# Neighbour mixing rewritten as broadcast multiply, reduce and in-place residual add, with scratch buffers re-aliased and output stores taken from x_all

A Trainium2 kernel in raw Bass, reviewed for correctness before it was run.

## The reference

~~~python
import numpy as np
import jax
import jax.numpy as jnp
def _softmax(x, axis=-1):
    return jax.nn.softmax(x, axis=axis)
def _gelu(x):
    return jax.nn.gelu(x, approximate=True)
def _silu(x):
    return jax.nn.silu(x)
def _sigmoid(x):
    return jax.nn.sigmoid(x)
def _layernorm(x, axis=-1, eps=1e-5):
    m = jnp.mean(x, axis=axis, keepdims=True)
    v = jnp.var(x, axis=axis, keepdims=True)
    return (x - m) / jnp.sqrt(v + eps)
def _scatter_add(tgt, idx, src, axis=0):
    return tgt.at[idx].add(src)
def _segment_sum(src, seg, n):
    return jax.ops.segment_sum(src, seg, n)
kernel_name = 'mk_adj_preln_d1_adj_128_438da9'
def setup_inputs(seed: int = 0):
    np.random.seed(seed)
    _w = jnp.asarray
    def _rec_inputs():
        import jax
        import jax.numpy as jnp
        _gk = jax.random.key(seed)
        x = 0.0002279 + 0.9999 * jax.random.normal(jax.random.fold_in(_gk, 1), (8192, 128), jnp.float32)
        _a = jax.random.bernoulli(jax.random.fold_in(_gk, 2), 0.000488281, (8192, 8192))
        adj = _a.astype(jnp.int32)
        return x, adj
    x, adj = _rec_inputs()
    def _L0_gnn_setup():
        import jax, jax.numpy as jnp
        import numpy as np
        N, D = (8192, 128)
        key = jax.random.key(seed)
        k1, k2, k3 = jax.random.split(key, 3)
        adj = jax.random.randint(k1, (N, N), 0, 2, dtype=jnp.int32)
        emb = jax.random.normal(k2, (N, D), dtype=jnp.float32)
        attn = jax.random.normal(k3, (2 * D, 1), dtype=jnp.float32)
        return {'adj': adj, 'emb': emb, 'attn': attn}
    _L0_gnn_all = _L0_gnn_setup()
    _L0_gnn_in = {k: v for k, v in _L0_gnn_all.items() if k in ('attn', )}
    del _L0_gnn_all
    return {
        "x": x,
        "adj": adj,
        "L0_gnn_attn": _L0_gnn_in["attn"],
    }
def reference(x, adj, L0_gnn_attn):
    import jax
    import jax.numpy as jnp
    def _L0_gnn_ref(adj, emb, attn):
        import jax, jax.numpy as jnp
        import numpy as np
        N, D = (8192, 128)
        d = emb.shape[1]
        s_i = emb @ attn[:d]
        s_j = emb @ attn[d:]
        e = jax.nn.leaky_relu(s_i + s_j.T, negative_slope=0.2)
        neg_inf = jnp.float32(-1000000000.0)
        e = e + jnp.where(adj > 0, jnp.float32(0.0), neg_inf)
        alpha = jax.nn.softmax(e, axis=1)
        return alpha @ emb
    h = jnp.maximum(_layernorm(x, axis=-1), 0.0)
    x = x + _L0_gnn_ref(adj, h, L0_gnn_attn)
    return x
_drawn_inputs = setup_inputs
def setup_inputs(seed=0):
    import zlib
    import numpy as np
    out = dict(_drawn_inputs(seed))
    spreads = {}
    factors = {}
    for name, (base, spread) in spreads.items():
        noise = np.random.default_rng([zlib.crc32(name.encode()), seed]).standard_normal(out[name].shape)
        drawn = base * np.exp(spread * noise) if base else spread * noise
        out[name] = jnp.asarray(drawn.astype(out[name].dtype))
    for name, factor in factors.items():
        out[name] = (out[name] * factor).astype(out[name].dtype)
    return out
~~~

## The kernel before

This version passed the check below.

Parts that the change does not touch are left out, as marked.

~~~python
import concourse.bass as bass
from concourse import mybir
from contextlib import ExitStack
def graph_attention_kernel(nc: bass.Bass, x: bass.AP, adj: bass.AP, attn: bass.AP, out: bass.AP):
    fp32, bf16, i32, fp8 = mybir.dt.float32, mybir.dt.bfloat16, mybir.dt.int32, mybir.dt.float8e3
    ALU = mybir.AluOpType
    ACT = mybir.ActivationFunctionType
    AX = mybir.AxisListType
    ds = bass.ds
    P = 128
    N, D = x.shape
    TILES = N // P
    PAIRS = TILES // 2
    HALF = N // 2
    CHUNKS = 8
    WORDS = N // CHUNKS
    BANK = 512
    BANKS = WORDS // BANK
    QUARTERS = 4
    PART = WORDS // QUARTERS
    CAND = 8 * QUARTERS
    CODES = CAND * CHUNKS
    DIGITS = CHUNKS // 2
    HALVES = 5
    SHIFTS = [3 * (c // 2) + 2 * (c % 2) for c in range(CHUNKS)]
    EACH = sum(8 ** d for d in range(DIGITS)) * WORDS
    UNIT = 11.0
    LOW = -34
    MANTISSA = 23
    INDEX = 10
    EXPONENT = 255 << MANTISSA
    FIRST = 127 + INDEX
    EMPTY = WORDS - 0.5
    SKIP = float(2 ** 20)
    COLS = D + 4
    ONE, SJ, SI, ROW = D, D + 1, D + 2, D + 3
    REC = CAND + 2
    SLOTS = 12
    OWN = 4
    SEG = 8
    SEGS = PAIRS // SEG
    DEEP = 16
    CLOSING = 3
    BODY = PAIRS - CLOSING
    DEEP_PARTS = (4, 4, 4, 4)
    DEEP_MIX = 6
    FAR = float(2 * N)
    MASKED = -1.0e9
    NOTHING = -1.0e30
    EPS = 1e-5
    CALM = 31.99
    XC = 4
    XT = TILES // XC
    RING = 3
    IDS = 4
    DC = 32
    DW = N // DC
    DB = DW // P
    LONE = 4
    EARLY = 25
    FIRST_STEP = EARLY + 1
    LAST = 1
    LONE_CAP = (64, 16)
    LONE_PARTS = (4, 1)
    PART_AT = (0, 0, 1, 2)
    SUMS = PART_AT[-1] + 1
    LONE_TILES = (slice(0, 2 * EARLY), slice(2 * EARLY, TILES))
    LONE_BUFS = 3
    DEAD = 40
    def early_parts(k):
        return [c for c in range(LONE_PARTS[0]) if PART_AT[c] == k]
    table = nc.dram_tensor("h_table", [N + 1, COLS], fp32).ap()
# ... lines 73 to 77 left out
    with ctx:
        def sb(name, shape, dt):
            return ctx.enter_context(nc.sbuf_tensor(name, shape, dt))
        def pb(name, shape, dt):
            return ctx.enter_context(nc.psum_tensor(name, shape, dt))
        def sem(name):
            return ctx.enter_context(nc.semaphore(name))
        adj_ring = sb("adj_ring", [P, HALVES, HALF], i32)
        sign_ring = sb("sign_ring", [P, 4, HALF], fp8)
        h_all = sb("h_all", [P, TILES, COLS], fp32)
        x_all = sb("x_all", [P, TILES, D], fp32)
        near = sb("near", [P, RING, SLOTS, COLS], fp32)
        near_m = sb("near_m", [P, DEEP, COLS], fp32)
        mixed = sb("mixed", [P, 2, 2, D], fp32)
        mixed_m = sb("mixed_m", [P, 2, D], fp32)
        x_m = sb("x_m", [P, D], fp32)
        extreme = sb("extreme", [P, 2], fp32)
        extreme_t = sb("extreme_t", [2, 1], fp32)
        most = sb("most", [P, 1], fp32)
        least_si = sb("least_si", [P, 1], fp32)
        wild = sb("wild", [P, TILES], fp32)
        pack_w = sb("pack_w", [P, DIGITS, P], bf16)
        place_w = sb("place_w", [P, P], bf16)
        place = sb("place", [P, WORDS], bf16)
        before = sb("before", [P, P], bf16)
# ... lines 103 to 109 left out
        half_neg = sb("half_neg", [P, 1], fp32)
        eps = sb("eps", [P, 1], fp32)
        eps_root = sb("eps_root", [P, 1], fp32)
        tile_no = sb("tile_no", [P, TILES], fp32)
        row_far = sb("row_far", [P, TILES], fp32)
        fresh = sb("fresh", [P, DC], fp32)
        top_sj = sb("top_sj", [P, 1], fp32)
        cand = sb("cand", [P, 2, 2, REC], fp32)
        cand_i = sb("cand_i", [P, 2, CAND], i32)
        codes = sb("codes", [P, 2, CAND, CHUNKS], i32)
        best = sb("best", [P, 4, OWN], fp32)
        unused = sb("unused", [P, SLOTS], fp32)
        chunk = sb("chunk", [P, SLOTS], i32)
        power = sb("power", [P, SLOTS], i32)
        offset = sb("offset", [P, SLOTS], fp32)
        near_id = sb("near_id", [P, IDS, SLOTS], i32)
        invalid = sb("invalid", [P, IDS, 4 * OWN], fp32)
        degree = sb("degree", [P, TILES, 2], fp32)
        fullest = sb("fullest", [P, 2], fp32)
# ... lines 129 to 133 left out
        flag = sb("flag", [P, 2, 2], bf16)
        key = sb("key", [P, TILES], fp32)
        one_hot = sb("one_hot", [P, 2, 2, P], fp32)
        score = sb("score", [P, 4 * OWN], fp32)
        valid_score = sb("valid_score", [P, 4 * OWN], fp32)
        leaky = sb("leaky", [P, 4 * OWN], fp32)
        top = sb("top", [P, 2], fp32)
        below = sb("below", [P, 2, 4 * OWN], fp32)
        weight = sb("weight", [P, 2, 4 * OWN], fp32)
        weight_n = sb("weight_n", [P, 4 * OWN], fp32)
        total = sb("total", [P, 2], fp32)
        inv = sb("inv", [P, 2], fp32)
        cand_m = sb("cand_m", [P, CAND], i32)
        best_m = sb("best_m", [P, DEEP], fp32)
        unused_m = sb("unused_m", [P, DEEP], fp32)
        chunk_m = sb("chunk_m", [P, DEEP], i32)
        absent_m = sb("absent_m", [P, DEEP], fp32)
        power_m = sb("power_m", [P, DEEP], i32)
        offset_m = sb("offset_m", [P, DEEP], fp32)
# ... lines 153 to 157 left out
        valid_m = sb("valid_m", [P, DEEP], fp32)
        leaky_m = sb("leaky_m", [P, DEEP], fp32)
        top_m = sb("top_m", [P, 1], fp32)
        below_m = sb("below_m", [P, DEEP], fp32)
        weight_m = sb("weight_m", [P, DEEP], fp32)
        total_m = sb("total_m", [P, 1], fp32)
        inv_m = sb("inv_m", [P, 1], fp32)
        weight_nm = sb("weight_nm", [P, DEEP], fp32)
        severe = sb("severe", [P, TILES], bf16)
        attn_b = mixed[:, 0, :, :].rearrange("p a d -> p (a d)")
        mean_row = mixed[0:1, 1, :, :].rearrange("p a d -> p (a d)")[:, 0:COLS]
        hot_flat = one_hot[:, :, :, :].rearrange("p e a k -> p (e a k)")
        stats = hot_flat[:, 0:6 * TILES].rearrange("p (t k) -> p t k", k=6)
        over, crowded, in_list, spilled, severe_1, severe_no = (
            hot_flat[:, i * TILES:(i + 1) * TILES] for i in range(6))
        above = hot_flat[:, 6 * TILES:7 * TILES]
        far_rows = hot_flat[:, 7 * TILES:8 * TILES].bitcast(i32)
        codes_flat = codes[:, :, :, :].rearrange("p a w c -> p (a w c)").bitcast(fp32)
        mean, var, gap, rstd, shift = (codes_flat[:, i * TILES:(i + 1) * TILES] for i in range(5))
        codes_m = codes[:, 0, :, :]
# ... lines 178 to 330 left out
        far_free = sem("far_free")
        dve_passed = sem("dve_passed")
        pool_passed = sem("pool_passed")
        sp_passed = sem("sp_passed")
        act_passed = sem("act_passed")
        pe_passed = sem("pe_passed")
        FIND = 16
        FLAG = 6
        SCORE = 6
        MIX = 18
        FIND_M = 13
        SCORE_M = 4
        MIX_M = 19
        SIZING = 11
        LONE_MARK = 6
        LONE_HOT = 8
        LONE_IDS = 6
        FAR_STEPS = 11
        MIXES = {p: [p - 2] for p in range(2, PAIRS)}
        block = ctx.enter_context(nc.Block())
        @block.sync
        def _(sp):
            for c in range(XC):
                sp.dma_start(x_all[:, c * XT:(c + 1) * XT, :], x_t[:, c * XT:(c + 1) * XT, :]).then_inc(x_in[c], 16)
                if c == 0:
                    sp.dma_start(attn_b[:, :], attn.rearrange("d o -> o d").broadcast_to([P, 2 * D])) \
                        .then_inc(attn_in, 16)
            def load_pair(p):
                for n in range(4 * p, 4 * p + 4):
                    if n >= HALVES:
                        sp.wait_ge(signed, n - HALVES + 1)
                    sp.dma_start(adj_ring[:, n % HALVES, :], adj_t[n // 2, :, (n % 2) * HALF:(n % 2 + 1) * HALF]) \
                        .then_inc(adj_in[n % HALVES], 16)
            def store_pair(g):
                sp.wait_ge(pair_mixed, g + 1)
                sp.dma_start(out_t[:, 2 * g:2 * g + 2, :], mixed[:, g % 2, :, :]).then_inc(stored[g % 2], 16)
            load_pair(0)
            load_pair(1)
            for p in range(2, PAIRS):
                load_pair(p)
                for g in MIXES.get(p - 2, []):
                    store_pair(g)
            for g in range(PAIRS - 4, BODY + 1):
                store_pair(g)
            sp.wait_ge(sizes_ready, 2)
            tiles = sp.value_load(far_tiles[0:1, 0:1], min_val=1, max_val=TILES)
            parts = sp.value_load(far_parts[0:1, 0:1], min_val=1, max_val=DC)
            with sp.Fori(0, tiles) as t:
                with sp.Fori(0, parts) as c:
                    sp.wait_ge(far_used, DC * t + c + 1)
                    sp.sem_inc(sp_passed, 1)
                    sp.dma_start(far_h, table[ds(c * DW + 1, DW), :].rearrange("(k q) c -> q k c", q=P)) \
                        .then_inc(far_h_in, 16)
                    sp.dma_start(far_adj, adj_t[ds(t, 1), :, ds(c * DW, DW)].rearrange("o p w -> (o p) w")) \
                        .then_inc(far_adj_in, 16)
                    sp.wait_ge(far_free, DC * t + c + 1)
                    sp.sem_inc(sp_passed, 1)
                    sp.dma_start(far_x, x_t[:, ds(t, 1), :].rearrange("p o d -> p (o d)")).then_inc(far_x_in, 16)
        @block.gpsimd
        def _(pool):
# ... lines 391 to 410 left out
            nc.gpsimd.affine_select(out=before[:, :], in_=ones[:, :], compare_op=ALU.is_gt, fill=0.0,
                                    base=0, pattern=[[1, P]], channel_multiplier=-1).then_inc(consts, 1)
            nc.gpsimd.memset(near[:, :, :, :], 0.0).then_inc(near_zeroed, 1)
            for c in range(CHUNKS):
                nc.gpsimd.memset(code_mask[:, c:c + 1], 2 ** SHIFTS[c] * WORDS + WORDS - 1)
# ... lines 416 to 434 left out
            last = slice((XC - 1) * XT, TILES)
            pool.wait_ge(scaled, 2 * XC)
            for t in range((XC - 1) * XT, TILES):
                nc.gpsimd.tensor_scalar(h_all[:, t, 0:D], x_all[:, t, :], rstd[:, t:t + 1], shift[:, t:t + 1],
# ... lines 439 to 441 left out
            for c in range(XC):
                pool.wait_ge(scores_ready, 2 * c + 2)
                pool.dma_start(table_t[:, c * XT:(c + 1) * XT, :], h_all[:, c * XT:(c + 1) * XT, :]) \
                    .then_inc(table_out, 16)
            pool.wait_ge(h_mean_ready, 2)
            pool.dma_start(table[0:1, :], mean_row).then_inc(table_out, 16)
            pool.wait_ge(table_out, 16 * (XC + 1))
            last_code = pool.to_reg(N)
            last_row = pool.to_reg(N - 1)
            pool.sem_inc(far_free, 1)
            def gather_pair(p):
                pool.wait_ge(near_id_ready, p + 1)
                if p >= RING:
                    pool.wait_ge(pair_mixed, p - RING + 1)
                for k in range(SLOTS):
                    pool.indirect_dma_start(
                        out=near[:, p % RING, k, :], out_offset=None, in_=table,
                        in_offset=bass.IndirectOffsetOnAxis(ap=near_id[:, p % IDS, k:k + 1], axis=0),
                        bounds_check=last_code, oob_is_err=False).then_inc(near_in[p % RING], 16)
            def gather_m(m, slots):
                if slots[0] == 0:
                    pool.wait_ge(id_m_ready, m + 1)
# ... lines 464 to 475 left out
            def store_m(m):
                pool.wait_ge(mixed_m_ready, m + 1)
                for e in range(2):
                    pool.wait_ge(stored[e], 16 * (m + 1) * SEG // 2)
                pool.indirect_dma_start(
                    out=out, out_offset=bass.IndirectOffsetOnAxis(ap=row_m[:, m % 2:m % 2 + 1], axis=0),
# ... lines 482 to 489 left out
            def store_lone(b):
                pool.wait_ge(lone_out_ready[b], 1)
                for e in range(2):
                    pool.wait_ge(stored[e], 16 * (((EARLY, PAIRS)[b] + 1 - e) // 2))
                pool.indirect_dma_start(
                    out=out, out_offset=bass.IndirectOffsetOnAxis(ap=lone_id[b][:, 0:1], axis=0),
                    in_=lone_out[b], in_offset=None,
                    bounds_check=last_row, oob_is_err=False).then_inc(lone_stored[b], 16)
            for p in range(PAIRS):
                gather_pair(p)
                if p >= SEG and p % SEG == DEEP_MIX:
                    store_m(p // SEG - 1)
                if p == FIRST_STEP + 2:
                    load_lone(0)
                m = p // SEG - 1
                if m >= 0 and p % SEG < len(DEEP_PARTS):
                    at = sum(DEEP_PARTS[:p % SEG])
                    gather_m(m, range(at, at + DEEP_PARTS[p % SEG]))
            gather_m(SEGS - 1, range(0, DEEP))
            load_lone(LAST)
            store_lone(0)
            pool.wait_ge(sizes_ready, 2)
            tiles = pool.value_load(far_tiles[0:1, 0:1], min_val=1, max_val=TILES)
            parts = pool.value_load(far_parts[0:1, 0:1], min_val=1, max_val=DC)
            for e in range(2):
                pool.wait_ge(stored[e], 16 * PAIRS // 2)
            with pool.Fori(0, tiles) as t:
                with pool.Fori(0, parts) as c:
# ... lines 518 to 531 left out
        def _(act):
            act.wait_ge(consts, 1)
            def sign_tile(t, halves=(0, 1)):
                for h in halves:
                    n = 2 * t + h
                    act.wait_ge(adj_in[n % HALVES], 16 * (n // HALVES) + 16)
                    if n >= 4:
                        act.wait_ge(packed, n - 3)
                    bytes_of = sign_ring[:, n % 4, :].rearrange("p (d i r) -> p d r i", d=DIGITS // 2, r=2)
                    nc.scalar.activation(bytes_of, adj_ring[:, n % HALVES, :].rearrange("p (d r i) -> p d r i", r=2, i=WORDS),
                                         ACT.Sign, bias=half_neg[:, :], saturate=False,
                                         accum_out=degree[:, t, h:h + 1]).then_inc(signed, 1)
            def root_quarter(c):
                cs = slice(c * XT, (c + 1) * XT)
                act.wait_ge(setup, 5 * c + 5)
                nc.scalar.activation(rstd[:, cs], var[:, cs], ACT.Sqrt, bias=eps[:, :]).then_inc(std_ready, 1)
            def relu_quarter(c):
                act.wait_ge(scaled, 2 * c + 2)
                for t in range(c * XT, (c + 1) * XT):
                    nc.scalar.activation(h_all[:, t, 0:D], x_all[:, t, :], ACT.Relu,
                                         bias=shift[:, t:t + 1], scale=rstd[:, t:t + 1]).then_inc(h_ready, 1)
            def exp_pair(g):
                act.wait_ge(below_ready, g + 1)
                nc.scalar.activation(weight[:, g % 2, :], below[:, g % 2, :], ACT.Exp).then_inc(weight_ready, 1)
            def exp_m(m):
                act.wait_ge(below_m_ready, m + 1)
                nc.scalar.activation(weight_m[:, :], below_m[:, :], ACT.Exp, accum_out=total_m[:, :]) \
                    .then_inc(weight_m_ready, 1)
            def write_diagonals(g):
                i = g - BODY
                act.wait_ge(weight_d_ready, i + 1)
                if i >= 2:
                    act.wait_ge(closing_ready, i - 1)
                for k in range(4 * OWN):
                    nc.scalar.activation(diagonal[:, i % 2, k, :], ident[:, :], ACT.Copy,
                                         scale=weight_d[:, i, k:k + 1]).then_inc(diagonal_ready, 1)
            def close_pair(g):
                act.wait_ge(closing_ready, g - BODY + 1)
                act.wait_ge(stored[g % 2], 16 * (g // 2))
                nc.scalar.activation(mixed[:, g % 2, :, :].rearrange("p a d -> p (a d)"), closing[g - BODY], ACT.Copy) \
                    .then_inc(pair_mixed, 1)
            def store_pair(g):
                act.wait_ge(pair_mixed, g + 1)
                act.dma_start(out_t[:, 2 * g:2 * g + 2, :], mixed[:, g % 2, :, :]).then_inc(stored[g % 2], 16)
            nc.scalar.activation(eps_root[:, :], eps[:, :], ACT.Sqrt)
            root_quarter(0)
            relu_quarter(0)
            root_quarter(1)
            relu_quarter(1)
            root_quarter(2)
            root_quarter(3)
            sign_tile(0)
            relu_quarter(2)
            sign_tile(1)
            def exp_lone(b, c):
                part = lone_p[b][c % len(lone_p[b])]
                act.wait_ge(lone_masked[b], c + 1)
                nc.scalar.activation(part, part, ACT.Exp).then_inc(lone_exp[b], 1)
            def exp_step(p):
                for g in MIXES.get(p, []):
                    exp_pair(g)
                for c in early_parts(p - 1 - FIRST_STEP):
                    exp_lone(0, c)
            for p in range(1, PAIRS):
                sign_tile(2 * p, (0,))
                exp_step(p - 1)
                sign_tile(2 * p, (1,))
                sign_tile(2 * p + 1, (0,))
                sign_tile(2 * p + 1, (1,))
                if p >= SEG and p % SEG == DEEP_MIX:
                    exp_m(p // SEG - 1)
            exp_step(PAIRS - 1)
            act.wait_ge(signed, 4 * PAIRS)
            write_diagonals(BODY)
            exp_pair(BODY + 1)
            close_pair(BODY)
            write_diagonals(BODY + 1)
            close_pair(BODY + 1)
            store_pair(BODY + 1)
            for c in range(LONE_PARTS[LAST]):
                exp_lone(LAST, c)
# ... lines 613 to 615 left out
            store_pair(BODY + 2)
            act.wait_ge(sizes_ready, 2)
            tiles = act.value_load(far_tiles[0:1, 0:1], min_val=1, max_val=TILES)
            parts = act.value_load(far_parts[0:1, 0:1], min_val=1, max_val=DC)
            with act.Fori(0, tiles) as t:
                with act.Fori(0, parts) as c:
                    act.wait_ge(far_neg_ready, DC * t + c + 1)
                    act.sem_inc(act_passed, 1)
                    nc.scalar.activation(far_p, far_masked, ACT.Exp, bias=far_neg[:, :]).then_inc(far_exp, 1)
                    nc.scalar.activation(far_scale[:, :], far_old[:, :], ACT.Exp, bias=far_neg[:, :]) \
                        .then_inc(far_exp, 1)
                    act.wait_ge(far_turned, DC * t + c + 1)
                    act.sem_inc(act_passed, 1)
                    nc.scalar.activation(far_pt, far_u, ACT.Copy).then_inc(far_pt_ready, 1)
            exp_m(SEGS - 1)
        @block.vector
        def _(dve):
            nc.vector.memset(h_all[:, :, ONE:ONE + 1], 1.0).then_inc(ones_ready, 1)
            def stats_quarter(c):
# ... lines 635 to 637 left out
                for t in range(c * XT, (c + 1) * XT):
                    nc.vector.bn_stats(out=stats[:, t, :], in_=x_all[:, t, :]).then_inc(stat_done, 1)
                dve.wait_ge(stat_done, (c + 1) * XT)
                nc.vector.tensor_tensor(mean[:, cs], stats[:, cs, 1], stats[:, cs, 4], ALU.add).then_inc(setup, 1)
# ... lines 642 to 685 left out
            def find_pair(p):
# ... lines 687 to 689 left out
                nc.vector.tensor_scalar(cand_i[:, :, :], cand[:, e, :, 0:CAND], 1.0 / UNIT, 3.0 * EACH,
                                        ALU.mult, ALU.add).then_inc(find, 1)
                nc.vector.tensor_copy(cand[:, e, :, CAND:REC], h_all[:, 2 * p:2 * p + 2, SI:ROW + 1]).then_inc(find, 1)
                dve.wait_ge(find, f + 1)
                nc.vector.tensor_scalar(cand_i[:, :, :], cand_i[:, :, :], EACH, None, ALU.bitwise_xor).then_inc(find, 1)
                dve.wait_ge(find, f + 3)
                nc.vector.tensor_tensor(
# ... lines 697 to 699 left out
                    .then_inc(find, 1)
                nc.vector.tensor_copy(cand[:, e, :, 0:CAND], cand_i[:, :, :]).then_inc(find, 1)
                dve.wait_ge(find, f + 4)
                nc.vector.max(out=best_f[:, 0:8], in_=codes[:, 0, :, :].rearrange("p w c -> p (w c)"))
# ... lines 704 to 792 left out
            def size_loop():
# ... lines 794 to 796 left out
                dve.wait_ge(sizing, 8)
                nc.vector.tensor_reduce(last_no[:, :], severe_no[:, :], AX.X, ALU.max).then_inc(sizing, 1)
                dve.wait_ge(sizing, 9)
                nc.vector.tensor_scalar(some[:, :], last_no[:, :], 1.0, float(DC - 1), ALU.min, ALU.mult) \
# ... lines 801 to 805 left out
            def score_pair(g):
                s = SCORE * g
                e = g % RING
                own = 2 * OWN
                dve.wait_ge(near_in[e], 16 * SLOTS * (g // RING) + 16 * SLOTS)
                nc.vector.tensor_scalar(score[:, 0:own], near[:, e, 0:own, SJ], h_all[:, 2 * g, SI:SI + 1], None,
                                        ALU.add).then_inc(scoring, 1)
# ... lines 813 to 822 left out
                dve.wait_ge(scoring, s + 5)
                leaky_k = leaky[:, :].rearrange("p (a k) -> p a k", a=2)
                nc.vector.tensor_reduce(top[:, :], leaky_k, AX.X, ALU.max).then_inc(scoring, 1)
                dve.wait_ge(scoring, s + 6)
                nc.vector.tensor_tensor(below[:, g % 2, :].rearrange("p (a k) -> p a k", a=2), leaky_k,
                                        top[:, :].unsqueeze(2).broadcast_to([P, 2, own]), ALU.subtract) \
                    .then_inc(below_ready, 1)
            def weigh_mix(g):
                m = MIX * g
                own = 2 * OWN
                dve.wait_ge(weight_ready, g + 1)
                weight_k = weight[:, g % 2, :].rearrange("p (a k) -> p a k", a=2)
                nc.vector.tensor_reduce(total[:, :], weight_k, AX.X, ALU.add).then_inc(mixing, 1)
                dve.wait_ge(mixing, m + 1)
                nc.vector.reciprocal(inv[:, :], total[:, :]).then_inc(mixing, 1)
                dve.wait_ge(mixing, m + 2)
                nc.vector.tensor_tensor(weight_n[:, :].rearrange("p (a k) -> p a k", a=2), weight_k,
                                        inv[:, :].unsqueeze(2).broadcast_to([P, 2, own]), ALU.mult) \
                    .then_inc(mixing, 1)
            def add_pair(g, ks):
                m = MIX * g
                e = g % RING
                own = 2 * OWN
                if ks[0] == 0:
                    dve.wait_ge(mixing, m + 3)
                    if g >= 2:
                        dve.wait_ge(stored[g % 2], 16 * (g // 2))
                done = 3 + 2 * ks[0]
                for k in ks:
                    for a in range(2):
                        slot = k if a == 0 else own + k if k < OWN else SLOTS - 1 - k
                        acc = mixed[:, g % 2, a, :]
                        base = x_all[:, 2 * g + a, :] if k == 0 else acc
                        if k > 0:
                            dve.wait_ge(mixing, m + done - 1)
                        ins = nc.vector.scalar_tensor_tensor(
                            acc, near[:, e, slot, 0:D], weight_n[:, a * own + k:a * own + k + 1], base,
                            ALU.mult, ALU.add)
                        final = k == own - 1 and a == 1
                        ins.then_inc(pair_mixed if final else mixing, 1)
                        done += 1
                assert done - 1 == MIX or ks[-1] < own - 1
            def weigh_pair(g):
                m = MIX * BODY + 2 * (g - BODY)
                dve.wait_ge(weight_ready, g + 1)
                weight_k = weight[:, g % 2, :].rearrange("p (a k) -> p a k", a=2)
                nc.vector.tensor_reduce(total[:, :], weight_k, AX.X, ALU.add).then_inc(mixing, 1)
                dve.wait_ge(mixing, m + 1)
                nc.vector.reciprocal(inv[:, :], total[:, :]).then_inc(mixing, 1)
                dve.wait_ge(mixing, m + 2)
                nc.vector.tensor_tensor(weight_d[:, g - BODY, :].rearrange("p (a k) -> p a k", a=2), weight_k,
                                        inv[:, :].unsqueeze(2).broadcast_to([P, 2, 2 * OWN]), ALU.mult) \
                    .then_inc(weight_d_ready, 1)
            def find_deep(m):
                f = FIND_M * m
                dve.wait_ge(listed, SEG * m + SEG)
                if m > 1:
                    dve.wait_ge(stored_m, 16 * (m - 1))
                nc.vector.tensor_copy(cand_m[:, :], listing[:, 0:CAND]).then_inc(find_m, 1)
                nc.vector.tensor_copy(si_m[:, :], listing[:, CAND:CAND + 1]).then_inc(find_m, 1)
                nc.vector.tensor_scalar(no_row_m[:, :], listing[:, CAND + 1:REC], 0.5, FAR, ALU.is_lt, ALU.mult) \
                    .then_inc(find_m, 1)
# ... lines 885 to 914 left out
            def score_deep(m):
# ... lines 916 to 925 left out
                dve.wait_ge(scoring_m, s + 3)
                nc.vector.tensor_reduce(top_m[:, :], leaky_m[:, :], AX.X, ALU.max).then_inc(scoring_m, 1)
                dve.wait_ge(scoring_m, s + 4)
                nc.vector.tensor_scalar(below_m[:, :], leaky_m[:, :], top_m[:, 0:1], None, ALU.subtract) \
                    .then_inc(below_m_ready, 1)
            def add_deep(m):
                s = MIX_M * m
                dve.wait_ge(weight_m_ready, m + 1)
# ... lines 934 to 940 left out
                for k in range(DEEP):
# ... lines 942 to 944 left out
                    else:
                        dve.wait_ge(mixing_m, s + 1 + k)
                        ins = nc.vector.scalar_tensor_tensor(
                            acc, near_m[:, k, 0:D], weight_nm[:, k:k + 1], acc, ALU.mult, ALU.add)
                    ins.then_inc(mixing_m, 1)
                dve.wait_ge(mixing_m, s + 2 + DEEP - 1)
                dve.wait_ge(x_m_in, 16 * m + 16)
                nc.vector.tensor_tensor(mixed_m[:, 0, :], mixed_m[:, 0, :], x_m[:, :], ALU.add).then_inc(mixing_m, 1)
                dve.wait_ge(mixing_m, s + MIX_M)
                nc.vector.tensor_tensor(mixed_m[:, 0, :], mixed_m[:, 0, :], mixed_m[:, 1, :], ALU.add) \
                    .then_inc(mixed_m_ready, 1)
            def lone_mark(b):
                ts = LONE_TILES[b]
                dve.wait_ge(flags_ready, ts.stop // 2)
                dve.wait_ge(bounds_ready, 5)
                if b == 0:
                    dve.wait_ge(pair_mixed, DEAD // 2)
                nc.vector.memset(lone_x[b], 0.0).then_inc(lone[b], 1)
                nc.vector.memset(lone_out[b], 0.0).then_inc(lone[b], 1)
                nc.vector.memset(lone_id[b], 2 * N).then_inc(lone[b], 1)
                nc.vector.scalar_tensor_tensor(lonely[b], excess[:, ts], -1.0, wild[:, ts], ALU.is_lt, ALU.mult) \
                    .then_inc(lone[b], 1)
                dve.wait_ge(lone[b], 4)
                nc.vector.tensor_tensor(lone_at[b], lonely[b], h_all[:, ts, ROW], ALU.mult).then_inc(lone[b], 1)
                dve.wait_ge(lone[b], 5)
                nc.vector.max(out=lone_top[b], in_=lone_at[b]).then_inc(lone[b], 1)
                dve.wait_ge(lone[b], LONE_MARK)
                nc.vector.tensor_scalar(lone_here[b], lone_top[b], 0.0, None, ALU.is_gt).then_inc(lone_here_ready[b], 1)
            def lone_compact(b):
# ... lines 974 to 979 left out
                nc.vector.tensor_tensor(equal, h_all[:, ts, ROW].unsqueeze(1).broadcast_to(form),
                                        top.unsqueeze(2).broadcast_to(form), ALU.is_equal).then_inc(lone[b], 1)
                dve.wait_ge(lone[b], n + 1)
                nc.vector.tensor_tensor(picks, equal, h_all[:, ts, SI].unsqueeze(1).broadcast_to(form), ALU.mult) \
                    .then_inc(lone[b], 1)
                dve.wait_ge(lone[b], n + 2)
                nc.vector.tensor_reduce(lone_si[b], picks, AX.X, ALU.add).then_inc(lone[b], 1)
                dve.wait_ge(lone_here_ready[b], 1)
                dve.wait_ge(lone_ranked[b], 1)
# ... lines 989 to 991 left out
                for k in range(LONE):
                    nc.vector.tensor_scalar(lone_hot[b][:, k, :], entry[:, 0:LONE_CAP[b]], lone_key[b][:, k:k + 1],
                                            None, ALU.is_equal).then_inc(lone_hot_ready[b], 1)
                nc.vector.tensor_reduce(lone_few[b], lone_total[:, 0:LONE], AX.X, ALU.add).then_inc(lone[b], 1)
                dve.wait_ge(lone[b], n + 5)
                nc.vector.scalar_tensor_tensor(lone_many[b], lone_total[:, LONE:LONE + 1], float(N), lone_few[b],
# ... lines 998 to 1025 left out
            def lone_part(b, c):
# ... lines 1027 to 1031 left out
                if c >= len(lone_p[b]):
                    dve.wait_ge(lone_summed[b], c - len(lone_p[b]) + 1)
                nc.vector.tensor_tensor(tiled, lone_si_b[b].unsqueeze(1).broadcast_to(form),
                                        h_all[:, ts, SJ].unsqueeze(2).broadcast_to(form), ALU.add) \
# ... lines 1036 to 1043 left out
            def lone_add(c):
# ... lines 1045 to 1047 left out
                if c == 0:
                    nc.vector.tensor_copy(acc, lone_sum[0]).then_inc(lone[0], 1)
                else:
                    dve.wait_ge(lone[0], n + c)
                    nc.vector.tensor_tensor(acc, acc, lone_sum[0], ALU.add).then_inc(lone[0], 1)
            def lone_end(b):
                n = LONE_MARK + LONE_HOT + LONE_IDS + (SUMS, 0)[b]
# ... lines 1055 to 1088 left out
            for c in range(XC):
                for a in range(2):
                    score_quarter(c, a)
            dve.wait_ge(scores_ready, 2 * XC)
            nc.vector.tensor_reduce(extreme[:, 0:1], h_all[:, :, SJ], AX.X, ALU.max).then_inc(extreme_ready, 1)
            nc.vector.tensor_reduce(extreme[:, 1:2], h_all[:, :, SJ], AX.X, ALU.min, negate=True) \
                .then_inc(extreme_ready, 1)
            dve.wait_ge(h_summed, 1)
            nc.vector.memset(mean_row[:, D:COLS], 0.0).then_inc(h_mean_ready, 1)
            nc.vector.tensor_scalar(mean_row[:, 0:D], listing[0:1, 0:D], 1.0 / N, None, ALU.mult) \
                .then_inc(h_mean_ready, 1)
            dve.wait_ge(consts, 4)
            max_tile(0)
            dve.wait_ge(extreme_turned, 1)
            nc.vector.tensor_reduce(extreme_t[:, :], rank[0:2, 0:P], AX.X, ALU.max).then_inc(extreme_t_ready, 1)
            max_tile(1)
            find_pair(0)
# ... lines 1106 to 1118 left out
            for p in range(1, PAIRS):
                mixes = MIXES.get(p, [])
                m = p // SEG - 1
                lone_begin(p)
                max_tile(2 * p)
                if p in (1, PAIRS - 1):
                    key_pair(p - 1)
                if m >= 0 and p % SEG == DEEP_MIX:
                    score_deep(m)
                for g in mixes:
                    score_pair(g)
                max_tile(2 * p + 1)
                if 1 < p < PAIRS - 1:
                    key_pair(p - 1)
                find_pair(p)
                if m >= 0 and p % SEG == DEEP_MIX:
                    add_deep(m)
                if p < PAIRS - 1:
                    for g in mixes:
                        weigh_mix(g)
                        add_pair(g, range(0, OWN))
                flag_pair(p)
                if m >= 0 and p % SEG == 0:
                    find_deep(m)
                if p == PAIRS - 1:
                    lone_mark(LAST)
                    key_pair(p)
                    weigh_pair(BODY)
                    lone_compact(LAST)
                    score_pair(BODY + 1)
                    find_deep(SEGS - 1)
                    weigh_pair(BODY + 1)
                    mark_severe()
                    lone_bounds(LAST)
                    size_loop()
                    dve.sem_inc(far_used, 1)
                    for c in range(LONE_PARTS[LAST]):
                        lone_part(LAST, c)
                    break
                lone_step(p)
                for g in mixes:
                    add_pair(g, range(OWN, 2 * OWN))
                lone_close(p)
            score_pair(BODY + 2)
            weigh_pair(BODY + 2)
            dve.wait_ge(sizes_ready, 2)
            tiles = dve.value_load(far_tiles[0:1, 0:1], min_val=1, max_val=TILES)
            parts = dve.value_load(far_parts[0:1, 0:1], min_val=1, max_val=DC)
            dve.wait_ge(sizing, SIZING)
            with dve.Fori(0, tiles) as t:
                with dve.Fori(0, parts) as c:
# ... lines 1170 to 1198 left out
                    step(6)
                    nc.vector.tensor_reduce(far_part[:, :], far_masked, AX.X, ALU.max).then_inc(far_step, 1)
                    step(7)
                    nc.vector.tensor_tensor(far_new[:, :], far_part[:, :], far_old[:, :], ALU.max).then_inc(far_step, 1)
# ... lines 1203 to 1397 left out
_INS = ['x', 'adj', 'L0_gnn_attn']
_OUTS = [((8192, 128), 'float32')]
def kernel(**inputs):
# ... lines 1401 to 1406 left out
    for name in _INS:
        a = _np.ascontiguousarray(inputs[name])
        arrays[f"in_{name}_dram"] = a
        args.append(nc.dram_tensor(f"in_{name}_dram", a.shape, _mybir.dt.from_np(a.dtype), kind="ExternalInput").ap())
    for i, (shape, dtype) in enumerate(_OUTS):
        dt = _mybir.dt.from_np(_np.dtype(dtype))
        args.append(nc.dram_tensor(f"out_{i}_dram", shape, dt, kind="ExternalOutput").ap())
# ... lines 1414 to 1417 left out
~~~

## The change

The mixing of gathered neighbours into each row pair took sixteen dependent multiply-adds on the Vector engine. The new version forms all eight weighted rows of a tile in a `terms` buffer with broadcast multiplies and sums them with one `tensor_reduce`. It then applies the softmax denominator and the residual in one `scalar_tensor_tensor` that updates `x_all` in place. Stores now read `x_all` directly, so `mixed` and `weight_n` disappear, and `codes`, `attn_b` and `mean_row` move onto `terms` and `sums` to save SBUF. The deep-row exp, add and store steps are also issued a little earlier within each pair's step.

~~~diff
--- before.py
+++ after.py
@@ -87,10 +87,11 @@
         h_all = sb("h_all", [P, TILES, COLS], fp32)
         x_all = sb("x_all", [P, TILES, D], fp32)
         near = sb("near", [P, RING, SLOTS, COLS], fp32)
         near_m = sb("near_m", [P, DEEP, COLS], fp32)
-        mixed = sb("mixed", [P, 2, 2, D], fp32)
         mixed_m = sb("mixed_m", [P, 2, D], fp32)
+        terms = sb("terms", [P, 2 * OWN, D], fp32)
+        sums = sb("sums", [P, 2, D], fp32)
         x_m = sb("x_m", [P, D], fp32)
         extreme = sb("extreme", [P, 2], fp32)
         extreme_t = sb("extreme_t", [2, 1], fp32)
         most = sb("most", [P, 1], fp32)
@@ -115,9 +116,10 @@
         fresh = sb("fresh", [P, DC], fp32)
         top_sj = sb("top_sj", [P, 1], fp32)
         cand = sb("cand", [P, 2, 2, REC], fp32)
         cand_i = sb("cand_i", [P, 2, CAND], i32)
-        codes = sb("codes", [P, 2, CAND, CHUNKS], i32)
+        codes = terms[:, :, :].rearrange("p k d -> p (k d)")[:, 0:2 * CODES].bitcast(i32) \
+            .rearrange("p (a w c) -> p a w c", a=2, c=CHUNKS)
         best = sb("best", [P, 4, OWN], fp32)
         unused = sb("unused", [P, SLOTS], fp32)
         chunk = sb("chunk", [P, SLOTS], i32)
         power = sb("power", [P, SLOTS], i32)
@@ -139,9 +141,8 @@
         leaky = sb("leaky", [P, 4 * OWN], fp32)
         top = sb("top", [P, 2], fp32)
         below = sb("below", [P, 2, 4 * OWN], fp32)
         weight = sb("weight", [P, 2, 4 * OWN], fp32)
-        weight_n = sb("weight_n", [P, 4 * OWN], fp32)
         total = sb("total", [P, 2], fp32)
         inv = sb("inv", [P, 2], fp32)
         cand_m = sb("cand_m", [P, CAND], i32)
         best_m = sb("best_m", [P, DEEP], fp32)
@@ -163,10 +164,10 @@
         total_m = sb("total_m", [P, 1], fp32)
         inv_m = sb("inv_m", [P, 1], fp32)
         weight_nm = sb("weight_nm", [P, DEEP], fp32)
         severe = sb("severe", [P, TILES], bf16)
-        attn_b = mixed[:, 0, :, :].rearrange("p a d -> p (a d)")
-        mean_row = mixed[0:1, 1, :, :].rearrange("p a d -> p (a d)")[:, 0:COLS]
+        attn_b = terms[:, 6:8, :].rearrange("p a d -> p (a d)")
+        mean_row = sums[0:1, :, :].rearrange("p a d -> p (a d)")[:, 0:COLS]
         hot_flat = one_hot[:, :, :, :].rearrange("p e a k -> p (e a k)")
         stats = hot_flat[:, 0:6 * TILES].rearrange("p (t k) -> p t k", k=6)
         over, crowded, in_list, spilled, severe_1, severe_no = (
             hot_flat[:, i * TILES:(i + 1) * TILES] for i in range(6))
@@ -336,9 +337,9 @@
         pe_passed = sem("pe_passed")
         FIND = 16
         FLAG = 6
         SCORE = 6
-        MIX = 18
+        MIX = 8
         FIND_M = 13
         SCORE_M = 4
         MIX_M = 19
         SIZING = 11
@@ -362,9 +363,11 @@
                     sp.dma_start(adj_ring[:, n % HALVES, :], adj_t[n // 2, :, (n % 2) * HALF:(n % 2 + 1) * HALF]) \
                         .then_inc(adj_in[n % HALVES], 16)
             def store_pair(g):
                 sp.wait_ge(pair_mixed, g + 1)
-                sp.dma_start(out_t[:, 2 * g:2 * g + 2, :], mixed[:, g % 2, :, :]).then_inc(stored[g % 2], 16)
+                if g >= 2:
+                    sp.wait_ge(stored[g % 2], 16 * (g // 2))
+                sp.dma_start(out_t[:, 2 * g:2 * g + 2, :], x_all[:, 2 * g:2 * g + 2, :]).then_inc(stored[g % 2], 16)
             load_pair(0)
             load_pair(1)
             for p in range(2, PAIRS):
                 load_pair(p)
@@ -495,11 +498,11 @@
                     out=out, out_offset=bass.IndirectOffsetOnAxis(ap=lone_id[b][:, 0:1], axis=0),
                     in_=lone_out[b], in_offset=None,
                     bounds_check=last_row, oob_is_err=False).then_inc(lone_stored[b], 16)
             for p in range(PAIRS):
-                gather_pair(p)
                 if p >= SEG and p % SEG == DEEP_MIX:
                     store_m(p // SEG - 1)
+                gather_pair(p)
                 if p == FIRST_STEP + 2:
                     load_lone(0)
                 m = p // SEG - 1
                 if m >= 0 and p % SEG < len(DEEP_PARTS):
@@ -566,14 +569,14 @@
                     nc.scalar.activation(diagonal[:, i % 2, k, :], ident[:, :], ACT.Copy,
                                          scale=weight_d[:, i, k:k + 1]).then_inc(diagonal_ready, 1)
             def close_pair(g):
                 act.wait_ge(closing_ready, g - BODY + 1)
-                act.wait_ge(stored[g % 2], 16 * (g // 2))
-                nc.scalar.activation(mixed[:, g % 2, :, :].rearrange("p a d -> p (a d)"), closing[g - BODY], ACT.Copy) \
+                nc.scalar.activation(x_all[:, 2 * g:2 * g + 2, :].rearrange("p a d -> p (a d)"), closing[g - BODY], ACT.Copy) \
                     .then_inc(pair_mixed, 1)
             def store_pair(g):
                 act.wait_ge(pair_mixed, g + 1)
-                act.dma_start(out_t[:, 2 * g:2 * g + 2, :], mixed[:, g % 2, :, :]).then_inc(stored[g % 2], 16)
+                act.wait_ge(stored[g % 2], 16 * (g // 2))
+                act.dma_start(out_t[:, 2 * g:2 * g + 2, :], x_all[:, 2 * g:2 * g + 2, :]).then_inc(stored[g % 2], 16)
             nc.scalar.activation(eps_root[:, :], eps[:, :], ACT.Sqrt)
             root_quarter(0)
             relu_quarter(0)
             root_quarter(1)
@@ -596,11 +599,11 @@
                 sign_tile(2 * p, (0,))
                 exp_step(p - 1)
                 sign_tile(2 * p, (1,))
                 sign_tile(2 * p + 1, (0,))
-                sign_tile(2 * p + 1, (1,))
                 if p >= SEG and p % SEG == DEEP_MIX:
                     exp_m(p // SEG - 1)
+                sign_tile(2 * p + 1, (1,))
             exp_step(PAIRS - 1)
             act.wait_ge(signed, 4 * PAIRS)
             write_diagonals(BODY)
             exp_pair(BODY + 1)
@@ -828,41 +831,39 @@
                                         top[:, :].unsqueeze(2).broadcast_to([P, 2, own]), ALU.subtract) \
                     .then_inc(below_ready, 1)
             def weigh_mix(g):
                 m = MIX * g
-                own = 2 * OWN
                 dve.wait_ge(weight_ready, g + 1)
                 weight_k = weight[:, g % 2, :].rearrange("p (a k) -> p a k", a=2)
                 nc.vector.tensor_reduce(total[:, :], weight_k, AX.X, ALU.add).then_inc(mixing, 1)
                 dve.wait_ge(mixing, m + 1)
                 nc.vector.reciprocal(inv[:, :], total[:, :]).then_inc(mixing, 1)
-                dve.wait_ge(mixing, m + 2)
-                nc.vector.tensor_tensor(weight_n[:, :].rearrange("p (a k) -> p a k", a=2), weight_k,
-                                        inv[:, :].unsqueeze(2).broadcast_to([P, 2, own]), ALU.mult) \
-                    .then_inc(mixing, 1)
-            def add_pair(g, ks):
-                m = MIX * g
+            def add_row(g, a):
+                m = MIX * g + 2 + 3 * a + (a > 0)
                 e = g % RING
                 own = 2 * OWN
-                if ks[0] == 0:
-                    dve.wait_ge(mixing, m + 3)
-                    if g >= 2:
-                        dve.wait_ge(stored[g % 2], 16 * (g // 2))
-                done = 3 + 2 * ks[0]
-                for k in ks:
-                    for a in range(2):
-                        slot = k if a == 0 else own + k if k < OWN else SLOTS - 1 - k
-                        acc = mixed[:, g % 2, a, :]
-                        base = x_all[:, 2 * g + a, :] if k == 0 else acc
-                        if k > 0:
-                            dve.wait_ge(mixing, m + done - 1)
-                        ins = nc.vector.scalar_tensor_tensor(
-                            acc, near[:, e, slot, 0:D], weight_n[:, a * own + k:a * own + k + 1], base,
-                            ALU.mult, ALU.add)
-                        final = k == own - 1 and a == 1
-                        ins.then_inc(pair_mixed if final else mixing, 1)
-                        done += 1
-                assert done - 1 == MIX or ks[-1] < own - 1
+                if a == 0:
+                    if g == 0:
+                        dve.wait_ge(table_out, 16 * (XC + 1))
+                    else:
+                        dve.wait_ge(pair_mixed, g)
+                    runs = [(slice(0, own), slice(0, own), slice(0, own))]
+                else:
+                    dve.wait_ge(mixing, m - 1)
+                    runs = [(slice(own, SLOTS), slice(own, own + OWN), slice(0, OWN)),
+                            (slice(own - 1, OWN - 1, -1), slice(own + OWN, 2 * own), slice(OWN, own))]
+                for slots, weights, at in runs:
+                    nc.vector.tensor_tensor(
+                        terms[:, at, :], near[:, e, slots, 0:D],
+                        weight[:, g % 2, weights].unsqueeze(2).broadcast_to([P, at.stop - at.start, D]), ALU.mult) \
+                        .then_inc(mixing, 1)
+                dve.wait_ge(mixing, m + len(runs))
+                nc.vector.tensor_reduce(sums[:, a, :], terms[:, :, :].rearrange("p k d -> p d k"),
+                                        AX.X, ALU.add).then_inc(mixing, 1)
+                dve.wait_ge(mixing, m + len(runs) + 1)
+                ins = nc.vector.scalar_tensor_tensor(x_all[:, 2 * g + a, :], sums[:, a, :], inv[:, a:a + 1],
+                                                     x_all[:, 2 * g + a, :], ALU.mult, ALU.add)
+                ins.then_inc(pair_mixed if a == 1 else mixing, 1)
             def weigh_pair(g):
                 m = MIX * BODY + 2 * (g - BODY)
                 dve.wait_ge(weight_ready, g + 1)
                 weight_k = weight[:, g % 2, :].rearrange("p (a k) -> p a k", a=2)
@@ -957,9 +958,10 @@
                 ts = LONE_TILES[b]
                 dve.wait_ge(flags_ready, ts.stop // 2)
                 dve.wait_ge(bounds_ready, 5)
                 if b == 0:
-                    dve.wait_ge(pair_mixed, DEAD // 2)
+                    for e in range(2):
+                        dve.wait_ge(stored[e], 16 * DEAD // 4)
                 nc.vector.memset(lone_x[b], 0.0).then_inc(lone[b], 1)
                 nc.vector.memset(lone_out[b], 0.0).then_inc(lone[b], 1)
                 nc.vector.memset(lone_id[b], 2 * N).then_inc(lone[b], 1)
                 nc.vector.scalar_tensor_tensor(lonely[b], excess[:, ts], -1.0, wild[:, ts], ALU.is_lt, ALU.mult) \
@@ -1126,18 +1128,18 @@
                 if m >= 0 and p % SEG == DEEP_MIX:
                     score_deep(m)
                 for g in mixes:
                     score_pair(g)
+                if m >= 0 and p % SEG == DEEP_MIX:
+                    add_deep(m)
                 max_tile(2 * p + 1)
                 if 1 < p < PAIRS - 1:
                     key_pair(p - 1)
                 find_pair(p)
-                if m >= 0 and p % SEG == DEEP_MIX:
-                    add_deep(m)
                 if p < PAIRS - 1:
                     for g in mixes:
                         weigh_mix(g)
-                        add_pair(g, range(0, OWN))
+                        add_row(g, 0)
                 flag_pair(p)
                 if m >= 0 and p % SEG == 0:
                     find_deep(m)
                 if p == PAIRS - 1:
@@ -1156,9 +1158,9 @@
                         lone_part(LAST, c)
                     break
                 lone_step(p)
                 for g in mixes:
-                    add_pair(g, range(OWN, 2 * OWN))
+                    add_row(g, 1)
                 lone_close(p)
             score_pair(BODY + 2)
             weigh_pair(BODY + 2)
             dve.wait_ge(sizes_ready, 2)
~~~

## The check

The check is the build for the chip, then a run in the instruction-level simulator with its race detector on. The run must end, and the outputs must be finite and agree with the reference within bounds. The ways it can end:

A. it passes
B. a data race: two accesses to the same memory (SBUF, PSUM or DRAM) that nothing orders, a PSUM bank conflict among them
C. a semaphore race: a wait that different increments can meet, or an increment or clear that is not ordered with a wait and can change what the wait sees
D. deadlock or hang: instructions wait on each other for ever, whether the build finds the cycle, the simulator stops, or the run times out
E. NaN or inf turns up in an output or on the way
F. wrong values: finite, but they differ from the reference by more than the check allows
G. a read of memory that was never written or still holds another tile's data, or an access out of bounds
H. the build refuses the kernel: no space, an operand or instruction that the hardware rules do not allow, or a check of the builder such as low-precision accumulation
I. the chip stops the program with an error

## The review, before the run

**`mixing` counts (least trust).** Only the Vector engine's mixing code increments this semaphore. The old `MIX = 18` accounted for it exactly: 3 in `weigh_mix`, plus 16 adds of which the last went to `pair_mixed`. An increment hidden elsewhere would have made the old waits pass early.

The new counts for pair g, relative to `8*g`:
- `weigh_mix`: the reduce brings it to 1 and the reciprocal to 2.
- `add_row(g, 0)`: m = 2 and there is one run. The multiply brings it to 3, and the wait for `m + len(runs)` = 3 passes. The reduce brings it to 4, and the wait for `m + len(runs) + 1` = 4 passes. The final op increments `mixing`, giving 5.
- `add_row(g, 1)`: `m = MIX * g + 2 + 3 * a + (a > 0)` gives m = 6. `dve.wait_ge(mixing, m - 1)` wants 5 and passes. The two runs bring the count to 7.
- Next is `dve.wait_ge(mixing, m + len(runs))`, which wants 6 + 2 = 8. The count is 7.

The increment that would make 8 belongs to the `tensor_reduce` placed after that wait in the same in-order stream. The following wait wants 9, one more than the 8 increments a pair ever makes.

The second run is counted twice, once in `(a > 0)` and once in `len(runs)`. Row 1's true base is 5. The total of 8 does match `MIX = 8`, so only the waits inside row 1 are wrong.

This first bites at p = 2, g = 0. `flag_pair(2)` and `lone_step(2)` sit between the two rows, but they keep their own semaphores. No other engine increments `mixing`, so the Vector engine stops for good. `pair_mixed` stays at 0. SP then blocks in `store_pair(0)`, Pool blocks in `gather_pair(3)` on `pair_mixed >= 1`, and the rest drains into waits.

**What could fail earlier.**
- `codes` takes elements 0–511 of `terms` (2 × 256) and `attn_b` takes 768–1023. They are disjoint, so `mean`…`shift` in `codes_flat` (320 elements) do not touch `attn_b`.
- The first write to `terms`, in `add_row(0, 0)`, follows `dve.wait_ge(table_out, 16 * (XC + 1))`. That implies the scores are done, Pool's normalisation is finished and the `mean_row` DMA has read `sums`. Safe.
- `find_pair(2)` reads `codes` before `weigh_mix(0)`, whose own waits sit ahead of the overwrite. Safe.
- Row 0's final op reads `inv`. The wait for 3 already covers the reciprocal.
- `x_all[:, 0, :]` is written in place after the relu reads that led to the scores and the table. Safe.
- The reversed slice `slice(own - 1, OWN - 1, -1)` selects slots 7..4, matching the old `SLOTS - 1 - k`. `SCORE = 6` leaves room for a third score instruction over the same reversed slots, so the builder probably accepts it.
- Shapes agree: 8×128 for row 0, and 4×128 twice for row 1. The reduce runs over a `p d k` view.
- SBUF grows by 5120 − 2048 − 2048 − 64 = 960 bytes per partition. Not every allocation is visible, so a small risk remains.

**Later code, sound if it were reached.**
- `lone_mark(0)` waits for `16 * DEAD // 4` = 160 on each `stored`. That is 10 stores per parity, or 20 pairs, so the stores from the 40 dead tiles are complete.
- `store_pair` waits for the previous store of the same parity, so no two transfers in flight share a `stored` semaphore.
- `weight[:, g % 2]` is rewritten only after `score_pair(g + 2)`, which follows row 1 of g.
- `near` is still released by `pair_mixed`.
- Dividing after the sum rather than before changes only rounding.

**Chances.** A 2, B 2, C 1, D 91, E 0, F 1, G 1, H 2, I 0.

Forecast: D.

## The result

The version deadlocked.

~~~text
DeadlockException: Deadlock detected!
simulate(): machine quiescent with 43 timeline(s) still parked — deadlock:
  core 0 I-1267: parked on SemWait { wait: SyncWait { sync_type: semaphore, id: 145, ant_name: Some("below_ready"), wait_mode: sem_ge_imm, wait_value: Some(2), wait_reg: None }, receive_overhead_ns: 8 }
  core 0 I-1269: parked on DeviceAcquire { device: Engine { engine: Activation, component: WAIT_STAGE }, role: OTHER, parts: DeviceParts { mask: 65535, mode: 0 } }
  core 0 I-2171: parked on SemWait { wait: SyncWait { sync_type: semaphore, id: 147, ant_name: Some("mixing"), wait_mode: sem_ge_imm, wait_value: Some(8), wait_reg: None }, receive_overhead_ns: 7 }
  core 0 I-2173: parked on DeviceAcquire { device: Engine { engine: DVE, component: WAIT_STAGE }, role: OTHER, parts: DeviceParts { mask: 65535, mode: 0 } }
  core 0 I-2175: parked on DeviceAcquire { device: Engine { engine: DVE, component: WAIT_STAGE }, role: OTHER, parts: DeviceParts { mask: 65535, mode: 0 } }
  core 0 I-5670: parked on DeviceAcquire { device: Engine { engine: PE, component: WAIT_STAGE }, role: OTHER, parts: DeviceParts { mask: 65535, mode: 0 } }
  core 0 I-5670: parked on SemWait { wait: SyncWait { sync_type: semaphore, id: 130, ant_name: Some("signed"), wait_mode: sem_ge_imm, wait_value: Some(18), wait_reg: None }, receive_overhead_ns: 29 }
  core 0 I-5671: parked on DeviceAcquire { device: Engine { engine: PE, component: WAIT_STAGE }, role: OTHER, parts: DeviceParts { mask: 65535, mode: 0 } }
  core 0 I-5672: parked on DeviceAcquire { device: Engine { engine: PE, component: WAIT_STAGE }, role: OTHER, parts: DeviceParts { mask: 65535, mode: 0 } }
  core 0 I-5673: parked on DeviceAcquire { device: Engine { engine: PE, component: WAIT_STAGE }, role: OTHER, parts: DeviceParts { mask: 65535, mode: 0 } }
  core 0 I-5675: parked on DeviceAcquire { device: Engine { engine: PE, component: WAIT_STAGE }, role: OTHER, parts: DeviceParts { mask: 65535, mode: 0 } }
  core 0 I-5676: parked on DeviceAcquire { device: Engine { engine: PE, component: WAIT_STAGE }, role: OTHER, parts: DeviceParts { mask: 65535, mode: 0 } }
  core 0 I-5678: parked on DeviceAcquire { device: Engine { engine: PE, component: WAIT_STAGE }, role: OTHER, parts: DeviceParts { mask: 65535, mode: 0 } }
  core 0 I-5679: parked on DeviceAcquire { device: Engine { engine: PE, component: WAIT_STAGE }, role: OTHER, parts: DeviceParts { mask: 65535, mode: 0 } }
  core 0 I-5684: parked on DeviceAcquire { device: Engine { engine: PE, component: WAIT_STAG
~~~

## The repair

A later version passed the same check. Against the failing version:

~~~diff
--- before.py
+++ after.py
@@ -832,19 +832,19 @@
                     .then_inc(below_ready, 1)
             def weigh_mix(g):
                 m = MIX * g
                 dve.wait_ge(weight_ready, g + 1)
                 weight_k = weight[:, g % 2, :].rearrange("p (a k) -> p a k", a=2)
                 nc.vector.tensor_reduce(total[:, :], weight_k, AX.X, ALU.add).then_inc(mixing, 1)
                 dve.wait_ge(mixing, m + 1)
                 nc.vector.reciprocal(inv[:, :], total[:, :]).then_inc(mixing, 1)
             def add_row(g, a):
-                m = MIX * g + 2 + 3 * a + (a > 0)
+                m = MIX * g + 2 + 3 * a
                 e = g % RING
                 own = 2 * OWN
                 if a == 0:
                     if g == 0:
                         dve.wait_ge(table_out, 16 * (XC + 1))
                     else:
                         dve.wait_ge(pair_mixed, g)
                     runs = [(slice(0, own), slice(0, own), slice(0, own))]
                 else:
~~~

## Why

**Fault.** The line `m = MIX * g + 2 + 3 * a + (a > 0)` in `add_row` gives row 1 a base that is one too high. Row 0 adds three increments to `mixing`: one multiply, one reduce, and the final `scalar_tensor_tensor`, which goes to `mixing` when `a == 0`. With the two from `weigh_mix`, row 1 starts at `8*g + 5`. The extra `(a > 0)` makes its base `8*g + 6`. Row 1's second multiply is already counted by `len(runs)`, so the base must not count it too.

**Arithmetic for g = 0.**
- `weigh_mix(0)`: the reduce and the reciprocal bring `mixing` to 2.
- `add_row(0, 0)`, m = 2: multiply 3, reduce 4, final op 5. Its waits want 3 and 4, and both are met.
- `add_row(0, 1)`, m = 6: the wait for `m - 1` = 5 passes, and two multiplies bring the count to 7.
- `dve.wait_ge(mixing, m + len(runs))` then wants 6 + 2 = 8.

In code order the waiter comes first: the increment that would make 8 is the `tensor_reduce` after it in the same Vector stream. The engine waits for its own later instruction. The message prints `mixing` with `wait_value: Some(8)`. In the printed code of the failing version no other wait on `mixing` has that value, since `weigh_mix(1)` begins at 9. The count of 7 is counted from the code; the message does not print it.

**How the stall spreads.** `MIXES` pairs trip p = 2 with g = 0, so the Vector engine stops near the end of trip 2.
- `score_pair(1)` belongs to trip 3 and lies behind the stop, so `below_ready` stays at 1.
- On the Activation engine, `exp_step(3)` runs in trip 4 and calls `exp_pair(1)`, which waits for `below_ready` 2. That is the printed wait.
- Before it, sixteen signs from tiles 0 to 7 and one half of tile 8 have been issued, 17 in all. The 18th, `sign_tile(8, (1,))`, stands behind `exp_pair(1)`.
- A PE instruction is printed waiting for `signed` 18. The PE code is left out, but the value fits.
- The entries on `WAIT_STAGE` look like instructions queued at the same engines behind these waits, though I-5670 is listed both there and at its own semaphore wait.

**Repair.** The only changed line is the base, now `2 + 3 * a`, so row 1 has m = 5 for g = 0.
- It waits for 4, which is row 0's reduce having finished reading `terms`.
- The two multiplies reach 6 and 7, and the wait for 7 covers both.
- The reduce reaches 8, and the wait for 8 lets the final op read `sums`.

The final op goes to `pair_mixed`. The pair total is 8, which equals `MIX`, so every later pair starts at the right base. `weigh_pair` agrees too, because pairs 0 to 28 use `add_row` and `BODY` is 29.

This cures the fault: each wait now names the increment of the instruction whose result, or whose last read, it needs. The first wait is one lower than before. It no longer waits for row 0's final op, but that op reads `sums[:, 0, :]`, which row 1 does not write.

Everything else in the change stayed as it was in the version that passed: the aliasing of `codes`, `attn_b` and `mean_row`, the in-place update of `x_all`, the store waits and the moved deep steps. They have nothing to do with this deadlock.

**Not settled.** The message is cut off, so the parked waits of SP and Pool are not seen.

## On a chip

It would very likely hang there too, though no chip run is shown: the wait and the only increment that could meet it are in one in-order Vector stream. This rests on the code and on the Trainium skill's "Debugging Trainium Hangs", which lists unsatisfiable semaphore waits among the causes of kernel-level hangs.

## The review in hindsight

The review was right in both letter and cause. The deciding step was running `mixing` through both rows with numbers: 2, 5, then 7 against a wait for 8. It then placed the missing increment in the `tensor_reduce` after that wait. It also saw that the total still equals `MIX = 8`, so checking the total alone would not have found the fault. It gave row 1's true base as 5, which is what the repair uses.

One side remark is weaker. It says "Pool blocks in `gather_pair(3)` on `pair_mixed >= 1`". In `gather_pair` the line `pool.wait_ge(near_id_ready, p + 1)` comes first. The ids of pair 3 should depend on `find_pair(3)`, which lies behind the stopped Vector engine, so Pool more likely parks there. The lines that raise `near_id_ready` are left out and the printed message does not reach Pool, so the point stays open. The forecast does not depend on it.

## What to carry to other kernels

When a change renumbers a shared semaphore, run the count instruction by instruction through every branch and compare each wait with the count at that point. A correct total per trip does not show that the waits inside the trip are right. Where a base and a length such as `len(runs)` are added in a wait, check that no instruction is counted in both. On an in-order engine, a wait above the count that all earlier increments of its own stream can reach can only be met from outside that stream; if nothing there increments that semaphore, the kernel stops.
